# Splitting the query staging on the SP queue into a store to DRAM and a later load into the stacked layout

A Trainium2 kernel in raw Bass, reviewed for correctness before it was run.

## The reference

~~~python
import numpy as np
import jax
import jax.numpy as jnp
def _softmax(x, axis=-1):
    return jax.nn.softmax(x, axis=axis)
def _gelu(x):
    return jax.nn.gelu(x, approximate=True)
def _silu(x):
    return jax.nn.silu(x)
def _sigmoid(x):
    return jax.nn.sigmoid(x)
def _layernorm(x, axis=-1, eps=1e-05):
    m = jnp.mean(x, axis=axis, keepdims=True)
    v = jnp.var(x, axis=axis, keepdims=True)
    return (x - m) / jnp.sqrt(v + eps)
def _scatter_add(tgt, idx, src, axis=0):
    return tgt.at[idx].add(src)
def _segment_sum(src, seg, n):
    return jax.ops.segment_sum(src, seg, n)
kernel_name = 'mk_decoder_postln_d1_seqx_r8_92580d'
def setup_inputs(seed: int=0):
    np.random.seed(seed)
    _w = jnp.asarray
    def _rec_inputs():
        import jax
        import jax.numpy as jnp
        _rk = jax.random.key(seed)
        x = -0.0002928 + 1 * jax.random.normal(jax.random.fold_in(_rk, 1), (32, 56, 128), jnp.float32)
        _lenS = 56 - jax.random.randint(jax.random.fold_in(_rk, 7), (32,), 0, max(1, 56 // 4) + 1, jnp.int32)
        _lenS2 = 1500 - jax.random.randint(jax.random.fold_in(_rk, 8), (32,), 0, max(1, 1500 // 4) + 1, jnp.int32)
        _ctx_1024P = jax.random.normal(jax.random.fold_in(_rk, 11), (32, 16, 128), jnp.float32)
        _ctx_1024c = jax.random.dirichlet(jax.random.fold_in(_rk, 511), 0.3 * jnp.ones((16,), jnp.float32), (32, 1500))
        _ctx_1024t = jnp.einsum('bsk,bkd->bsd', _ctx_1024c, _ctx_1024P)
        _ctx_1024t = _ctx_1024t * jax.lax.rsqrt(jnp.mean(jnp.square(_ctx_1024t)) + 1e-12) * 0.953939
        ctx_1024 = -1.39393e-06 + 0.999914 * (_ctx_1024t + 0.3 * jax.random.normal(jax.random.fold_in(_rk, 611), (32, 1500, 128), jnp.float32))
        return (x, ctx_1024)
    x, ctx_1024 = _rec_inputs()
    def _L0_attn_setup():
        import jax, jax.numpy as jnp
        import numpy as np
        DIM = 128
        HEADS = 16
        HEAD_DIM = DIM // HEADS
        FEAT = 32
        B, N = (4, 512)
        def _elu1(x):
            return jnp.where(x > 0, x + 1.0, jnp.exp(x))
        key = jax.random.key(seed)
        k_x, k_qkv, k_proj, k_wo, k_bo = jax.random.split(key, 5)
        x = jax.random.normal(k_x, (B, N, DIM), dtype=jnp.float32)
        w_qkv = jax.random.normal(k_qkv, (DIM, 3 * DIM), dtype=jnp.float32) * (1.0 / np.sqrt(DIM))
        proj_matrix = jax.random.normal(k_proj, (HEADS, HEAD_DIM, FEAT), dtype=jnp.float32) * (1.0 / np.sqrt(HEAD_DIM))
        w_out = jax.random.normal(k_wo, (DIM, DIM), dtype=jnp.float32) * (1.0 / np.sqrt(DIM))
        b_out = jax.random.normal(k_bo, (DIM,), dtype=jnp.float32) * 0.01
        return {'x': x, 'w_qkv': w_qkv, 'proj_matrix': proj_matrix, 'w_out': w_out, 'b_out': b_out}
    _L0_attn_all = _L0_attn_setup()
    _L0_attn_in = {k: v for k, v in _L0_attn_all.items() if k in ('w_qkv', 'proj_matrix', 'w_out', 'b_out')}
    del _L0_attn_all
    def _L0_xattn_setup():
        import jax, jax.numpy as jnp
        import numpy as np
        import math
        B, S, D, H = (2, 256, 128, 16)
        DK = D // H
        key = jax.random.key(seed)
        ks = jax.random.split(key, 11)
        s = 1.0 / math.sqrt(D)
        return {'q': jax.random.normal(ks[0], (B, S, D), jnp.float32), 'k': jax.random.normal(ks[1], (B, S, D), jnp.float32), 'v': jax.random.normal(ks[2], (B, S, D), jnp.float32), 'Wq': jax.random.normal(ks[3], (D, D), jnp.float32) * s, 'bq': jax.random.normal(ks[4], (D,), jnp.float32) * s, 'Wk': jax.random.normal(ks[5], (D, D), jnp.float32) * s, 'bk': jax.random.normal(ks[6], (D,), jnp.float32) * s, 'Wv': jax.random.normal(ks[7], (D, D), jnp.float32) * s, 'bv': jax.random.normal(ks[8], (D,), jnp.float32) * s, 'Wo': jax.random.normal(ks[9], (D, D), jnp.float32) * s, 'bo': jax.random.normal(ks[10], (D,), jnp.float32) * s}
    _L0_xattn_all = _L0_xattn_setup()
    _L0_xattn_in = {k: v for k, v in _L0_xattn_all.items() if k in ('Wq', 'bq', 'Wk', 'bk', 'Wv', 'bv', 'Wo', 'bo')}
    del _L0_xattn_all
    def _L0_ffn_setup():
        import jax, jax.numpy as jnp
        import numpy as np
        B, S, D_MODEL, D_FF = (4, 256, 128, 512)
        def _quantum_transform(hidden, theta, w_real, w_imag):
            imag = w_imag * jnp.sin(theta + hidden * 0.1)
            quantum_phase = jnp.cos(theta) * w_real + jnp.sin(theta) * w_imag
            return hidden + quantum_phase * imag * 0.1
        key = jax.random.key(seed)
        ks = jax.random.split(key, 8)
        return {'x': jax.random.normal(ks[0], (B, S, D_MODEL), dtype=jnp.float32), 'W1': jax.random.normal(ks[1], (D_MODEL, D_FF), dtype=jnp.float32) * (1.0 / np.sqrt(D_MODEL)), 'b1': jnp.zeros((D_FF,), dtype=jnp.float32), 'quantum_phases': jax.random.normal(ks[2], (D_FF,), dtype=jnp.float32) * (2.0 * np.pi), 'quantum_weights_real': jax.random.normal(ks[3], (D_FF,), dtype=jnp.float32) * 0.1, 'quantum_weights_imag': jax.random.normal(ks[4], (D_FF,), dtype=jnp.float32) * 0.1, 'W2': jax.random.normal(ks[5], (D_FF, D_MODEL), dtype=jnp.float32) * (1.0 / np.sqrt(D_FF)), 'b2': jnp.zeros((D_MODEL,), dtype=jnp.float32)}
    _L0_ffn_all = _L0_ffn_setup()
    _L0_ffn_in = {k: v for k, v in _L0_ffn_all.items() if k in ('W1', 'b1', 'quantum_phases', 'quantum_weights_real', 'quantum_weights_imag', 'W2', 'b2')}
    del _L0_ffn_all
    return {'x': x, 'ctx_1024': ctx_1024, 'L0_attn_w_qkv': _L0_attn_in['w_qkv'], 'L0_attn_proj_matrix': _L0_attn_in['proj_matrix'], 'L0_attn_w_out': _L0_attn_in['w_out'], 'L0_attn_b_out': _L0_attn_in['b_out'], 'L0_xattn_Wq': _L0_xattn_in['Wq'], 'L0_xattn_bq': _L0_xattn_in['bq'], 'L0_xattn_Wk': _L0_xattn_in['Wk'], 'L0_xattn_bk': _L0_xattn_in['bk'], 'L0_xattn_Wv': _L0_xattn_in['Wv'], 'L0_xattn_bv': _L0_xattn_in['bv'], 'L0_xattn_Wo': _L0_xattn_in['Wo'], 'L0_xattn_bo': _L0_xattn_in['bo'], 'L0_ffn_W1': _L0_ffn_in['W1'], 'L0_ffn_b1': _L0_ffn_in['b1'], 'L0_ffn_quantum_phases': _L0_ffn_in['quantum_phases'], 'L0_ffn_quantum_weights_real': _L0_ffn_in['quantum_weights_real'], 'L0_ffn_quantum_weights_imag': _L0_ffn_in['quantum_weights_imag'], 'L0_ffn_W2': _L0_ffn_in['W2'], 'L0_ffn_b2': _L0_ffn_in['b2']}
def reference(x, ctx_1024, L0_attn_w_qkv, L0_attn_proj_matrix, L0_attn_w_out, L0_attn_b_out, L0_xattn_Wq, L0_xattn_bq, L0_xattn_Wk, L0_xattn_bk, L0_xattn_Wv, L0_xattn_bv, L0_xattn_Wo, L0_xattn_bo, L0_ffn_W1, L0_ffn_b1, L0_ffn_quantum_phases, L0_ffn_quantum_weights_real, L0_ffn_quantum_weights_imag, L0_ffn_W2, L0_ffn_b2):
    import jax
    import jax.numpy as jnp
    def _L0_attn_ref(x, w_qkv, proj_matrix, w_out, b_out):
        import jax, jax.numpy as jnp
        import numpy as np
        DIM = 128
        HEADS = 16
        HEAD_DIM = DIM // HEADS
        FEAT = 32
        B, N = (4, 512)
        def _elu1(x):
            return jnp.where(x > 0, x + 1.0, jnp.exp(x))
        b, n, d = x.shape
        h, hd = (HEADS, HEAD_DIM)
        qkv = x @ w_qkv
        q, k, v = jnp.split(qkv, 3, axis=-1)
        to_heads = lambda t: t.reshape(b, n, h, hd).transpose(0, 2, 1, 3)
        q, k, v = (to_heads(q), to_heads(k), to_heads(v))
        q_proj = _elu1(jnp.einsum('bhnd,hdf->bhnf', q, proj_matrix))
        k_proj = _elu1(jnp.einsum('bhnd,hdf->bhnf', k, proj_matrix))
        kv = jnp.einsum('bhnf,bhnd->bhfd', k_proj, v)
        attn = jnp.einsum('bhnf,bhfd->bhnd', q_proj, kv)
        k_sum = k_proj.sum(axis=2)
        z = 1.0 / (jnp.einsum('bhnf,bhf->bhn', q_proj, k_sum) + 1e-08)
        attn = attn * z[..., None]
        out = attn.transpose(0, 2, 1, 3).reshape(b, n, d)
        return out @ w_out + b_out
    def _L0_xattn_ref(q, k, v, Wq, bq, Wk, bk, Wv, bv, Wo, bo):
        import jax, jax.numpy as jnp
        import numpy as np
        import math
        B, S, D, H = (2, 256, 128, 16)
        DK = D // H
        bs = q.shape[0]
        qh = (q @ Wq.T + bq).reshape(bs, -1, H, DK).transpose(0, 2, 1, 3)
        kh = (k @ Wk.T + bk).reshape(bs, -1, H, DK).transpose(0, 2, 1, 3)
        vh = (v @ Wv.T + bv).reshape(bs, -1, H, DK).transpose(0, 2, 1, 3)
        scores = jnp.einsum('bhqd,bhkd->bhqk', qh, kh) / math.sqrt(DK)
        attn = jax.nn.softmax(scores, axis=-1)
        out = jnp.einsum('bhqk,bhkd->bhqd', attn, vh)
        concat = out.transpose(0, 2, 1, 3).reshape(bs, -1, D)
        return concat @ Wo.T + bo
    def _L0_ffn_ref(x, W1, b1, quantum_phases, quantum_weights_real, quantum_weights_imag, W2, b2):
        import jax, jax.numpy as jnp
        import numpy as np
        B, S, D_MODEL, D_FF = (4, 256, 128, 512)
        def _quantum_transform(hidden, theta, w_real, w_imag):
            imag = w_imag * jnp.sin(theta + hidden * 0.1)
            quantum_phase = jnp.cos(theta) * w_real + jnp.sin(theta) * w_imag
            return hidden + quantum_phase * imag * 0.1
        hidden = jnp.einsum('bsd,df->bsf', x, W1) + b1
        q = _quantum_transform(hidden, quantum_phases, quantum_weights_real, quantum_weights_imag)
        act = jax.nn.relu(q)
        return jnp.einsum('bsf,fd->bsd', act, W2) + b2
    x = _layernorm(x + _L0_attn_ref(x, L0_attn_w_qkv, L0_attn_proj_matrix, L0_attn_w_out, L0_attn_b_out), axis=-1)
    x = _layernorm(x + _L0_xattn_ref(x, ctx_1024, ctx_1024, L0_xattn_Wq, L0_xattn_bq, L0_xattn_Wk, L0_xattn_bk, L0_xattn_Wv, L0_xattn_bv, L0_xattn_Wo, L0_xattn_bo), axis=-1)
    x = _layernorm(x + _L0_ffn_ref(x, L0_ffn_W1, L0_ffn_b1, L0_ffn_quantum_phases, L0_ffn_quantum_weights_real, L0_ffn_quantum_weights_imag, L0_ffn_W2, L0_ffn_b2), axis=-1)
    return x
_drawn_inputs = setup_inputs
def setup_inputs(seed=0):
    import zlib
    import numpy as np
    out = dict(_drawn_inputs(seed))
    spreads = {'L0_ffn_b1': (0.0, 0.1), 'L0_ffn_b2': (0.0, 0.1)}
    factors = {'L0_attn_proj_matrix': 3.079,
     'L0_attn_b_out': 6.353,
     'L0_xattn_bq': 3.242,
     'L0_xattn_bk': 64.0,
     'L0_ffn_quantum_phases': 8.0,
     'L0_ffn_quantum_weights_real': 34.796,
     'L0_ffn_quantum_weights_imag': 8.0}
    for name, (base, spread) in spreads.items():
        noise = np.random.default_rng([zlib.crc32(name.encode()), seed]).standard_normal(out[name].shape)
        drawn = base * np.exp(spread * noise) if base else spread * noise
        out[name] = jnp.asarray(drawn.astype(out[name].dtype))
    for name, factor in factors.items():
        out[name] = (out[name] * factor).astype(out[name].dtype)
    return out
~~~

## The kernel before

This version passed the check below.

Parts that the change does not touch are left out, as marked.

~~~python
from contextlib import ExitStack
import numpy as np
import concourse.bass as bass
from concourse import mybir
F32 = mybir.dt.float32
F16 = mybir.dt.float16
ALU = mybir.AluOpType
ACT = mybir.ActivationFunctionType
AX = mybir.AxisListType
P = 128
B, N, D = 32, 56, 128
S = 1500
H, HD = 16, 8
FEAT = 32
FF = 512
SLOT = 64
QUADS = B // 8
QT = 8 * SLOT
G = 4
GC = 4 * N
HQ = H * N
KP = 125
KT = S // KP
KC = 3
CH = S // KC
MB = HQ // P
NM = MB * KC
HALF = P // 2
PAIR = 2 * N
PART = 2 * HD
SHIFT = 64.0
SHIFTS = float(np.full(2, SHIFT, np.float16).view(np.float32)[0])
PBUF = 4
RING = 4
RING_AT = 3
KVW = 33
SCALE = float(HD) ** -0.5
EPS = 1e-5
ROUND = 1.5 * 2.0 ** 23
INV2PI = float(1.0 / (2.0 * np.pi))
TWO_PI_BELOW = 6.283185
# ... lines 42 to 44 left out
PACK = {}
# ... lines 46 to 52 left out
PACKW = _at
PACK_FIRST = PACK["WkT"][0]
# ... lines 55 to 57 left out
def words(t):
    return t[:, :, :].rearrange("p g n -> p (g n)").bitcast(F32)
def settle(engine, counter):
    engine.nop().then_inc(counter, 1)
STORE_ORDER = (0, 1, 3, 2)
END_SLOT = 3
END_UNITS = {2: "T", 4: "Z", 5: "Y"}
X2T_STEPS = (2, 4, 6)
FBUF = 4
PROJECT_LAG = 5
AHEAD = 2
ROOT_UNIT = 4
EARLY_M = 7
U1_SHIFT = 3
PAIR_KINDS = ("T", "Z", "Y")
VW = 48
M_ORDER = ((3, 0), (0, 0), (1, 0), (4, 0), (5, 0), (2, 0), (6, 0), (0, 1), (1, 1), (4, 1), (5, 1), (2, 1),
           (6, 1), (3, 1), (0, 2), (4, 2), (3, 2), (1, 2), (5, 2), (2, 2), (6, 2))
PAIRS = (8, 14, 17, 19, 2, 5)
SHARED = MB // 2
PLAN = ((("M1", "M1", "M1", "K2"), ("M1",), ("M1",)),
# ... lines 79 to 83 left out
O_COPY = (0, 1)
# ... lines 85 to 102 left out
def ring_slots():
    rounds = [[unit for step in unit_plan(u) for part in step for unit in part] for u in range(2)]
    return [{unit: (k + u * U1_SHIFT) % RING for k, unit in enumerate(units)} for u, units in enumerate(rounds)]
def left_in_ring(slots, u, s1, s2, before):
    left = {}
# ... lines 108 to 117 left out
def build(nc, ctx_dram, x_dram, pack_dram, out_dram):
    with ExitStack() as stack:
        pack = stack.enter_context(nc.sbuf_tensor("pack", [P, PACKW], F32))
# ... lines 121 to 130 left out
        for name, shape in (("b2_all", [P, P]), ("x_all", [P, QUADS, 4 * D]),
                            ("u_bias", [P, 4]), ("s_coef", [P, 4])):
            shared[name] = stack.enter_context(nc.sbuf_tensor(name, shape, F32))
        psum = stack.enter_context(nc.psum_tensor("psum", [P, 8, 512], F32))
        shared["psum"], shared["banks"] = psum, [psum[:, i, :] for i in range(8)]
        decoder_block(nc, ctx_dram, x_dram, pack_dram, out_dram, shared)
def ln_stats(dve, src, stats, mv, sems, q):
# ... lines 138 to 141 left out
    dve.wait_ge(stats_done, q + 1)
    settle(dve, settled)
    for p in range(4):
        last = dve.bn_aggr(mv[:, p, :], stats[:, p, :])
# ... lines 146 to 152 left out
def decoder_block(nc, ctx_dram, x_dram, pack_dram, out_dram, m):
# ... lines 154 to 158 left out
    with ExitStack() as stack:
        def sb(name, shape, dt=F32):
            return stack.enter_context(nc.sbuf_tensor(name, shape, dt))
        def sem(name):
            return stack.enter_context(nc.semaphore(name))
# ... lines 164 to 173 left out
        xres = sb("xres", [P, 4 * D])
        xT = sb("xT", [P, QT])
        e_buf = sb("e_buf", [P, 4, 512])
        kf = sb("kf", [P, 4, H * FEAT])
        qf = sb("qf", [P, G, QT])
        v_s = sb("v_s", [P, 4 * G, 2, KVW])
        kvn = sb("kvn", [P, 2, 2, 8, 32])
        kvd = sb("kvd", [P, 2, 2, 8, 32])
        den = sb("den", [P, QT])
        rden = sb("rden", [P, QT])
        aT = sb("aT", [P, QT])
        xr = sb("xr", [P, 4 * D])
        x1 = sb("x1", [P, 4 * D])
        x1T = sb("x1T", [P, QT])
        qh = sb("qh", [P, B * SLOT], F16)
        ql = sb("ql", [P, B * SLOT], F16)
        q_stack = sb("q_stack", [P, G, B * SLOT], F16)
        stats, mv = sb("stats", [P, 4, 6]), sb("mv", [P, 4, 2])
        std, rstd = sb("std", [P, 4]), sb("rstd", [P, 4])
        ang = sb("ang", [P, 8, 4])
        theta_r = sb("theta_r", [P, 4])
        pack_first, pack_rest, x_zeroed = sem("pack_first"), sem("pack_rest"), sem("x_zeroed")
        x_first, x_rest, consts = sem("x_first"), sem("x_rest"), sem("consts")
        v_zeros, v_ones, c_zeroed = sem("v_zeros"), sem("v_ones"), sem("c_zeroed")
        fold_ps, fold_sb, row_ps, row_done = sem("fold_ps"), sem("fold_sb"), sem("row_ps"), sem("row_done")
        split_hi, split_done = sem("split_hi"), sem("split_done")
        c_step, turns_in, sin_done = sem("c_step"), sem("turns_in"), sem("sin_done")
        xq_ready, xres_ready, xT_ps, xT_sb = sem("xq_ready"), sem("xres_ready"), sem("xT_ps"), sem("xT_sb")
        feat_ps, feat_act, feat_done = sem("feat_ps"), sem("feat_act"), sem("feat_done")
        v_ps, v_sb, kv_ps, kv_sb = sem("v_ps"), sem("v_sb"), sem("kv_ps"), sem("kv_sb")
        at_ps, den_done, rden_done, aT_done = sem("at_ps"), sem("den_done"), sem("rden_done"), sem("aT_done")
        yo_ps, xr_done = sem("yo_ps"), sem("xr_done")
        ln1_stats, ln1_var, ln1_std, ln1_rstd = sem("ln1_stats"), sem("ln1_var"), sem("ln1_std"), sem("ln1_rstd")
        x1_done, x1_kept = sem("x1_done"), sem("x1_kept")
        x1T_ps, x1T_sb, q_ps, qh_done, ql_done = (sem("x1T_ps"), sem("x1T_sb"), sem("q_ps"), sem("qh_done"),
                                                  sem("ql_done"))
        q_stored, q_stacked, k_stored = sem("q_stored"), sem("q_stacked"), sem("k_stored")
        q_dram = nc.dram_tensor("q_halves", (2, P, B * SLOT), F16, kind="Internal").ap()
        k_dram = nc.dram_tensor("k_halves", (2, 2, P, S), F16, kind="Internal").ap()
        sp_settled, pool_settled, dve_settled = sem("sp_settled"), sem("pool_settled"), sem("dve_settled")
        mask_kv = w("maskKV").rearrange("p (e a c) -> p e a c", e=1, a=1).to_broadcast([P, 2, 8, 32])
        x_view = x_dram.rearrange("(a e) n d -> e n a d", e=2)
        c_in = sb("c_in", [P, 2, S])
        c_hl = sb("c_hl", [P, 2, 2, S + 4], F16)
        kh = [sb(f"kh{i}", [P, S], F16) for i in range(2)]
        kl = [sb(f"kl{i}", [P, S], F16) for i in range(2)]
        k32 = sb("k32", [P, S])
        k_stack = [sb(f"k_stack{i}", [P, G, S + 4], F16) for i in range(2)]
        q_diag = [sb(f"q_diag{i}", [P, HQ // 2], F16) for i in range(2)]
        q_max = [sb(f"q_max{i}", [P, HQ], F16) for i in range(2)]
        v_ext = [sb(f"v_ext{i}", [P, KT * G * VW + 8]) for i in range(2)]
        probs = sb("probs", [P, PBUF, HQ])
        mx = sb("mx", [P, NM])
        mrow = sb("mrow", [P, MB])
        m16, mT = sb("m16", [P, MB], F16), sb("mT", [MB, P], F16)
        ident16 = sb("ident16", [P, P], F16)
        o_sb = sb("o_sb", [P, 4, 2, SLOT])
        r_tok = sb("r_tok", [P, 4, G])
        o_tok = sb("o_tok", [P, P])
        oT = sb("oT", [P, P])
        c_loaded, c_hi, c_split = [sem("c_loaded0"), sem("c_loaded1")], sem("c_hi"), sem("c_split")
        ready = {k: sem(f"unit_{k}") for k in "KVMXTZY"}
        k32_done, kh_done, kl_done, v_done, mx_done = sem("k32_done"), sem("kh_done"), sem("kl_done"), sem("v_done"), sem("mx_done")
        m_fold, m_cast, m_ready, m_placed = sem("m_fold"), sem("m_cast"), sem("m_ready"), sem("m_placed")
        qd_ready, qm_ready, k_stacked = sem("qd_ready"), sem("qm_ready"), sem("k_stacked")
        s_ready, p_ready, pv_done = sem("s_ready"), sem("p_ready"), sem("pv_done")
        o_copied, r_inv, o_ready, y_added = sem("o_copied"), sem("r_inv"), sem("o_ready"), sem("y_added")
        oT_done, bv_ready, c_row_ps, c_row = sem("oT_done"), sem("bv_ready"), sem("c_row_ps"), sem("c_row")
        init, o_zeroed = sem("init"), sem("o_zeroed")
        INIT = 2 + 4
        relu_buf = probs[:, :, :].rearrange("p b n -> p (b n)")[:, 0:4 * 512].rearrange("p (u n) -> p u n", u=4)
        x2T = kf
        hid = [qf, probs[:, :, :].rearrange("p b n -> p (b n)")[:, 0:G * QT].rearrange("p (g n) -> p g n", g=G)]
        turns = e_buf
        whole = c_in[:, :, :].rearrange("p b n -> p (b n)")[:, 0:FBUF * QT].rearrange("p (f n) -> p f n", n=QT)
        sine, z = (t[:, :, :].rearrange("p g n -> p (g n)").bitcast(F32)[:, 0:FBUF * QT].rearrange(
            "p (f n) -> p f n", f=FBUF) for t in k_stack)
        stats_f, mv_f = sb("stats_f", [P, 4 * QUADS, 6]), sb("mv_f", [P, 2, 4 * QUADS, 2])
        std_f, rstd_f = sb("std_f", [P, 2, 4 * QUADS]), sb("rstd_f", [P, 2, 4 * QUADS])
        ln_stats_done, ln_var, ln_std, ln_rstd = ([sem(f"ln{k}_{what}") for k in (2, 3)]
                                                  for what in ("stats", "var", "std", "rstd"))
        x2_done, x2T_ps, x2T_sb, x2b_done, h_ps = (sem("x2_done"), sem("x2T_ps"), sem("x2T_sb"), sem("x2b_done"),
                                                   sem("h_ps"))
        turns_ready, whole_ready, frac_ready, sine_ready = (sem("turns_ready"), sem("whole_ready"),
                                                            sem("frac_ready"), sem("sine_ready"))
        z_ready, hid_ready, f_ps, y_done, out_ready, stored = (sem("z_ready"), sem("hid_ready"), sem("f_ps"),
                                                               sem("y_done"), sem("out_ready"), sem("stored"))
        UNITS = QUADS * G
        LAST = QUADS - 1
        W1, W2 = w("W1"), w("W2").rearrange("p (g n) -> p g n", g=G)
        out_view = out_dram.rearrange("(q p e) n d -> q e n p d", q=QUADS, e=2)
        X2T_BANK, F_BANKS = banks[5], (banks[4], banks[7])
        scores = banks[0:RING_AT]
        ring = banks[RING_AT:RING_AT + RING]
        O = banks[7]
        PER = {"K1": KC, "K2": KC, "V": KC, "M1": NM, "M2": NM, "X": 1, "T": 1, "Z": 1, "Y": 1}
        DONE = {"K1": k32_done, "K2": k32_done, "V": v_done, "M1": mx_done, "M2": mx_done, "X": m_ready, "T": o_ready, "Z": oT_done,
                "Y": y_added}
        with nc.Block() as block:
            @block.sync
            def _(sp):
                sp.dma_start(pack[:, 0:PACK_FIRST], pack_dram[:, 0:PACK_FIRST]).then_inc(pack_first, 16)
                sp.wait_ge(x_zeroed, 1)
                for e in range(2):
                    sp.dma_start(x_pairs[SLOT * e:SLOT * e + N, 0:4, :], x_view[e, :, 0:4, :]
                                 ).then_inc(x_first, 16)
                sp.dma_start(pack[:, PACK_FIRST:], pack_dram[:, PACK_FIRST:]).then_inc(pack_rest, 16)
                for e in range(2):
                    sp.dma_start(x_pairs[SLOT * e:SLOT * e + N, 4:, :], x_view[e, :, 4:, :]
                                 ).then_inc(x_rest, 16)
                def load(n, buf):
                    src = ctx_dram[bass.ds(n, 1), :, :].rearrange("o d s -> d (o s)")
                    sp.dma_start(c_in[:, buf, :], src).then_inc(c_loaded[buf], 16)
                load(0, 0)
                load(1, 1)
                def stack_q(q):
                    sp.wait_ge(ql_done, q + 1)
                    settle(sp, sp_settled)
                    wait_past(sp, q_stacked, q * 128)
                    if not isinstance(q, int):
                        settle(sp, sp_settled)
                    for part, values in enumerate((qh, ql)):
                        sp.dma_start(q_dram[part, :, bass.ds(q * QT, QT)], values[:, bass.ds(q * QT, QT)]
                                     ).then_inc(q_stored, 16)
                    sp.wait_ge(q_stored, q * 32 + 32)
                    settle(sp, sp_settled)
                    for c, part in enumerate((0, 1, 0, 0)):
                        for half in range(2):
                            to, rows = HALF * half + PART * c, slice(HALF * half, HALF * half + HALF)
                            sp.dma_start(q_stack[to:to + PART, :, bass.ds(q * QT, QT)],
                                         q_dram[part, rows, bass.ds(q * QT, QT)].rearrange("(g p) n -> p g n", p=PART)
                                         ).then_inc(q_stacked, 16)
                sp.wait_ge(c_split, KC)
                load(2, 0)
                sp.wait_ge(c_split, 2 * KC)
                load(3, 1)
                stack_q(0)
                with sp.Fori(1, QUADS - 1) as q:
                    stack_q(q)
                def store_k(n, u):
                    sp.wait_ge(kl_done, (n + 1) * KC)
                    settle(sp, sp_settled)
                    wait_past(sp, k_stacked, (n - 1) * 96)
                    settle(sp, sp_settled)
                    for part, values in enumerate((kh[u], kl[u])):
                        sp.dma_start(k_dram[u, part, :, :], values[:, :]).then_inc(k_stored, 16)
                def load_k(n, u):
                    if not isinstance(n, int) or n > 1:
                        sp.wait_ge(s_ready, (n - 1) * 2 * KT)
                        settle(sp, sp_settled)
                    sp.wait_ge(k_stored, n * 32 + 32)
                    settle(sp, sp_settled)
                    for c, part in enumerate((0, 0, 1)):
                        for half in range(2):
                            to, rows = HALF * half + PART * c, slice(HALF * half, HALF * half + HALF)
                            sp.dma_start(k_stack[u][to:to + PART, :, 0:S],
                                         k_dram[u, part, rows, :].rearrange("(g p) s -> p g s", p=PART)
                                         ).then_inc(k_stacked, 16)
                def place_m(n, u):
                    sp.wait_ge(qd_ready, n + 1)
                    settle(sp, sp_settled)
                    sp.wait_ge(m_ready, n + 1)
                    settle(sp, sp_settled)
                    for half in range(2):
                        row = HALF * half + 3 * PART
                        whole, part = slice(4 * half, 4 * half + 3), slice(HALF * half, HALF * half + HALF)
                        at = HALF * half
                        sp.dma_start(q_diag[u][row:row + 1, at:at + 3 * P].rearrange("o (r c) -> o r c", c=P),
                                     mT[whole, :]).then_inc(m_placed, 16)
                        at = 3 * P * (1 - half)
                        sp.dma_start(q_diag[u][row:row + 1, at:at + HALF], mT[3:4, part]).then_inc(m_placed, 16)
                sp.wait_ge(init, INIT)
                store_k(0, 0)
                load_k(0, 0)
                place_m(0, 0)
                store_k(1, 1)
                def body(b, u, s2, s1, load4):
                    if s2:
                        load_k(b + 1, 1 - u)
                        place_m(b + 1, 1 - u)
                    if load4:
                        sp.wait_ge(c_split, (b + 3) * KC)
                        settle(sp, sp_settled)
                        load(b + 4, u)
                    if s1:
                        store_k(b + 2, u)
                body(0, 0, True, True, True)
                stack_q(QUADS - 1)
                body(1, 1, True, True, True)
                with sp.Fori(1, (B - 4) // 2) as i:
                    for u in range(2):
                        body(i * 2 + u, u, True, True, True)
                for b in range(B - 4, B):
                    body(b, b % 2, b + 1 < B, b + 2 < B, b + 4 < B)
                for count, q in enumerate(STORE_ORDER):
                    sp.wait_ge(out_ready, count + 1)
                    for e in range(2):
                        sp.dma_start(out_view[q, e, :, :, :],
                                     x_all[SLOT * e:SLOT * e + N, q, :].rearrange("r (p d) -> r p d", p=4)
                                     ).then_inc(stored, 16)
                sp.wait_ge(stored, QUADS * 32)
            @block.gpsimd
            def _(pool):
                pool.memset(x_all[:, :, :], 0.0).then_inc(x_zeroed, 1)
                for t, value in ((ones, 1.0), (minus_half, -0.5), (eps_z, 1e-8)):
                    pool.memset(t[:], value).then_inc(consts, 1)
                for t in v_ext:
                    pool.memset(t[:, :], 1.0).then_inc(init, 1)
                def x_quad(q):
                    return x_all[:, bass.ds(q, 1), :].rearrange("p o n -> p (o n)")
                def copy_x(q):
                    if isinstance(q, int) and q == 0:
                        pool.wait_ge(x_first, 32)
                    else:
                        pool.wait_ge(x_rest, 32)
                        pool.wait_ge(xT_ps, q)
                        settle(pool, pool_settled)
                    nc.gpsimd.tensor_copy(xq[:, :], x_quad(q)).then_inc(xq_ready, 1)
                def add_b_out(q):
                    if isinstance(q, int) and q == 0:
                        pool.wait_ge(row_done, 2)
                    else:
                        pool.wait_ge(xr_done, q)
                        settle(pool, pool_settled)
                    nc.gpsimd.tensor_tensor(
                        xres[:, :].rearrange("p (a d) -> p a d", a=4), x_quad(q).rearrange("p (a d) -> p a d", a=4),
                        b_all[:, :].rearrange("p (o d) -> p o d", o=1).to_broadcast([P, 4, D]),
                        ALU.add).then_inc(xres_ready, 1)
                def root(q):
                    pool.wait_ge(ln1_var, q + 1)
                    settle(pool, pool_settled)
                    nc.gpsimd.tensor_scalar(std[:, :], mv[:, :, 1], EPS, None, ALU.add).then_inc(ln1_std, 1)
                    pool.wait_ge(ln1_std, q + 1)
                    nc.gpsimd.tensor_tensor(rstd[:, :], std[:, :], minus_half[:, 0:4], ALU.pow).then_inc(ln1_rstd, 1)
                def root_f(k, lo, hi, count):
                    pool.wait_ge(ln_var[k], count)
                    nc.gpsimd.tensor_scalar(std_f[:, k, lo:hi], mv_f[:, k, lo:hi, 1], EPS, None, ALU.add
                                            ).then_inc(ln_std[k], 1)
                    pool.wait_ge(ln_std[k], 1 if lo == 0 else 2)
                    nc.gpsimd.tensor_tensor(rstd_f[:, k, lo:hi], std_f[:, k, lo:hi], minus_half[:, lo:hi], ALU.pow
                                            ).then_inc(ln_rstd[k], 1)
                def keep_x1(q):
                    pool.wait_ge(x1_done, q + 1)
                    pool.wait_ge(xres_ready, q + 1)
                    settle(pool, pool_settled)
                    nc.gpsimd.tensor_tensor(
                        x_quad(q).rearrange("p (a d) -> p a d", a=4), x1[:, :].rearrange("p (a d) -> p a d", a=4),
                        c_all[:, :].rearrange("p (o d) -> p o d", o=1).to_broadcast([P, 4, D]),
                        ALU.add).then_inc(x1_kept, 1)
                def split(n, buf, half, i):
                    if i == 0:
                        wait_past(pool, ready["V"], (n - 1) * KC)
                        if not isinstance(n, int):
                            settle(pool, pool_settled)
                        pool.wait_ge(c_loaded[buf], half * 16 + 16)
                        settle(pool, pool_settled)
                    keys = slice(i * CH, (i + 1) * CH)
                    nc.gpsimd.tensor_copy(c_hl[:, buf, 0, keys], c_in[:, buf, keys]).then_inc(c_hi, 1)
                    pool.wait_ge(c_hi, n * KC + i + 1)
                    nc.gpsimd.tensor_tensor(c_hl[:, buf, 1, keys], c_in[:, buf, keys], c_hl[:, buf, 0, keys],
                                            ALU.subtract).then_inc(c_split, 1)
                def kcast(n, i, u):
                    if i == 0:
                        wait_past(pool, ready["M"], (n - 1) * NM)
                        wait_past(pool, k_stored, (n - 1) * 32)
                        if not isinstance(n, int):
                            settle(pool, pool_settled)
                    pool.wait_ge(k32_done, n * KC + i + 1)
                    settle(pool, pool_settled)
                    nc.gpsimd.tensor_copy(kh[u][:, i * CH:(i + 1) * CH], k32[:, i * CH:(i + 1) * CH]).then_inc(kh_done, 1)
                def ksub(n, i, u):
                    pool.wait_ge(kh_done, n * KC + i + 1)
                    keys = slice(i * CH, (i + 1) * CH)
                    nc.gpsimd.tensor_tensor(kl[u][:, keys], k32[:, keys], kh[u][:, keys],
                                            ALU.subtract).then_inc(kl_done, 1)
                def diag_q(n, u):
                    if not isinstance(n, int) or n > 1:
                        pool.wait_ge(s_ready, (n - 1) * 2 * KT)
                        settle(pool, pool_settled)
                    q = q_stack[:, :, bass.ds(n * SLOT, N)].rearrange("p g (o n) -> p g o n", o=1)
                    nc.gpsimd.tensor_tensor(
                        q_diag[u][:, :].rearrange("p (g h n) -> p g h n", g=G, h=2),
                        q.to_broadcast([P, G, 2, N]),
                        w("maskQ").rearrange("p (o h e) -> p o h e", o=1, e=1).to_broadcast([P, G, 2, N]),
                        ALU.mult).then_inc(qd_ready, 1)
                def max_q(n, u):
                    if not isinstance(n, int) or n > 1:
                        pool.wait_ge(ready["M"], (n - 1) * NM)
                        settle(pool, pool_settled)
                    q = qh[:, bass.ds(n * SLOT, N)].rearrange("p (o n) -> p o n", o=1)
                    nc.gpsimd.tensor_tensor(
                        q_max[u][:, :].rearrange("p (h n) -> p h n", h=H), q.to_broadcast([P, H, N]),
                        w("maskM").rearrange("p (h o) -> p h o", o=1).to_broadcast([P, H, N]),
                        ALU.mult).then_inc(qm_ready, 1)
# ... lines 468 to 499 left out
                for i in range(KC):
                    kcast(1, i, 1)
                    ksub(1, i, 1)
                def body(b, pair, u, s1, s2, fresh=False):
                    if s1 and not fresh:
                        split(b + 2, u, pair + 1, 0)
# ... lines 506 to 518 left out
                for b in range(2):
                    body(b, 0, b, True, True, b == 0)
                pool.wait_ge(q_stacked, 128 * QUADS)
                with pool.Fori(1, B // 2 - 1) as i:
                    for u in range(2):
                        body(i * 2 + u, i, u, True, True)
                for b in range(B - 2, B):
                    body(b, b // 2, b % 2, False, b + 1 < B)
                def add_b2(q):
                    pool.wait_ge(x2T_ps, q + 1)
# ... lines 529 to 545 left out
            def _(act):
                for i, dst in enumerate((wqp, wkp)):
                    act.wait_ge(fold_ps, i + 1)
                    nc.scalar.copy(dst[:, :], banks[2 + i]).then_inc(fold_sb, 1)
# ... lines 550 to 578 left out
                def q_hi(q):
                    act.wait_ge(q_ps, q + 1)
                    nc.scalar.activation(qh[:, bass.ds(q * QT, QT)], banks[1], ACT.Identity,
                                         bias=w("bq")).then_inc(qh_done, 1)
                def exp(b, t):
# ... lines 584 to 626 left out
                for i in range(KC):
                    k_copy(1, i, banks[early_bank("K1", i)])
                def body(b, u, s1, s2):
                    def copies(units):
                        for kind, i in units:
# ... lines 632 to 638 left out
                            if kind == "K2" and s1:
                                k_copy(b + 2, i, bank)
                    for m, (one, two, three) in enumerate(plans[u]):
                        exp(b, 2 * m)
                        if not s2 and 2 * m in X2T_STEPS:
# ... lines 644 to 650 left out
                for b in range(2):
                    body(b, b % 2, True, True)
                with act.Fori(1, B // 2 - 1) as i:
                    for u in range(2):
                        body(i * 2 + u, u, True, True)
                body(B - 2, 0, False, True)
                body(B - 1, 1, False, False)
                def turn(k):
                    act.wait_ge(h_ps, k + 1)
# ... lines 660 to 673 left out
            def _(pe):
                pe.wait_ge(pack_first, 16)
                for i, name in enumerate(("wqT", "wkT")):
                    nc.tensor.matmul(banks[2 + i], w(name), w("proj"), start=True, stop=True).then_inc(fold_ps, 1)
                pe.wait_ge(consts, 3)
# ... lines 679 to 683 left out
                def x_T(q):
# ... lines 685 to 687 left out
                    last.then_inc(xT_ps, 1)
                def values(q):
                    pe.wait_ge(xT_sb, q + 1)
                    for p in range(4):
# ... lines 692 to 742 left out
                def front(q, back, ahead):
                    values(q)
                    for u in range(5):
                        features(q, u)
# ... lines 747 to 774 left out
                def unit(kind, i, n, u, bank, before):
                    release(before)
                    if kind in ("K1", "K2"):
                        pe.wait_ge(c_split, n * KC + i + 1)
                        for k, (wt, part) in enumerate(((WkH, 0), (WkH, 1), (WkL, 0))):
                            last = nc.tensor.matmul(bank[:, 0:CH], wt[:, :], c_hl[:, u, part, i * CH:(i + 1) * CH],
                                                    start=(k == 0), stop=(k == 2))
                    elif kind == "V":
                        if i == 0:
                            pe.wait_ge(c_split, (n + 1) * KC)
                        for j in range(4):
                            at = (4 * i + j) * KP
                            for k, (part, wt) in enumerate(((0, WvH), (1, WvH), (0, WvL))):
                                last = nc.tensor.matmul(bank[:, j * P:(j + 1) * P], c_hl[:, u, part, at:at + P],
                                                        wt[:, :], start=(k == 0), stop=(k == 2))
                    elif kind in ("M1", "M2"):
# ... lines 791 to 848 left out
                def of_batch(kind, b, pair):
                    return {"K2": b + 2, "M2": b + 2, "T": pair - 1, "Z": pair - 1, "Y": pair - 1}.get(kind, b + 1)
                def body(b, pair, u, s1, s2, before, held):
                    held = dict(held)
                    def go(units):
                        for kind, i in units:
                            if active(kind, s1, s2, before):
# ... lines 856 to 859 left out
                                held[slot] = (kind, i, n)
                    for m, (one, two, three) in enumerate(plans[u]):
                        score(b, 2 * m, u)
                        if not s2 and 2 * m in X2T_STEPS:
# ... lines 864 to 933 left out
                early("M1", 1, range(EARLY_M))
                pe.wait_ge(ql_done, QUADS)
                pe.wait_ge(o_zeroed, 1)
                body(0, 0, 0, True, True, False, {s: held[RING_AT + s] for s in range(RING)})
                body(1, 0, 1, True, True, True, held_by(0, 0, 0, True, True, False))
                with pe.Fori(1, B // 2 - 1) as i:
                    body(i * 2, i, 0, True, True, True, held_by(i * 2 - 1, i - 1, 1, True, True, True))
                    body(i * 2 + 1, i, 1, True, True, True, held_by(i * 2, i, 0, True, True, True))
                last = B // 2 - 1
                body(B - 2, last, 0, False, True, True, held_by(B - 3, last - 1, 1, True, True, True))
                body(B - 1, last, 1, False, False, True, held_by(B - 2, last, 0, False, True, True))
                pe.wait_ge(p_ready, B * 2 * KT)
                for k in range(UNITS + PROJECT_LAG):
# ... lines 947 to 955 left out
            def _(dve):
# ... lines 957 to 994 left out
                def q_lo(q):
                    dve.wait_ge(qh_done, q + 1)
                    dve.scalar_tensor_tensor(ql[:, bass.ds(q * QT, QT)], banks[1], w("bq"),
                                             qh[:, bass.ds(q * QT, QT)], ALU.add, ALU.subtract).then_inc(ql_done, 1)
                def attend(q):
                    dve.wait_ge(den_done, q + 1)
# ... lines 1001 to 1064 left out
                def normalise_o(pair, bank):
# ... lines 1066 to 1070 left out
                    r = r_tok[:, :, :].rearrange("p (a h) (j o) -> p a h j o", h=2, o=1)
                    values = bank.rearrange("p (a h j c) -> p a h j c", a=2, h=2, j=G)
                    for h in range(2):
                        at = HD + HD * h
                        last = dve.tensor_tensor(to[:, :, h, :, :], values[:, :, h, :, at:at + HD],
                                                 r[:, :, h, :, :].to_broadcast([P, 2, G, HD]), ALU.mult)
                    last.then_inc(o_ready, 1)
# ... lines 1078 to 1080 left out
                def add_y(pair, bank):
                    dve.wait_ge(ready["Y"], pair + 1)
                    xs = x_pairs[:, bass.ds(pair, 1), :].rearrange("p o d -> p (o d)")
                    dve.tensor_tensor(xs, bank[:, 0:D], xs, ALU.add).then_inc(y_added, 1)
                def o_copy(b, u):
# ... lines 1086 to 1124 left out
                early = range(4 * LAST)
                def body(b, pair, u, s1, s2, before):
                    def reduce(units):
                        for kind, i in units:
# ... lines 1129 to 1143 left out
                            if kind == "Y" and before:
                                add_y(pair - 1, bank)
                    for m, parts in enumerate(plans[u]):
                        if (m, -1) == O_COPY and before and s2:
                            o_copy(b - 1, 1 - u)
                        for part, units in enumerate(parts):
                            reduce(units)
                            if (m, part) == O_COPY and before and s2:
                                o_copy(b - 1, 1 - u)
                for b in range(2):
                    body(b, 0, b, True, True, b > 0)
                with dve.Fori(1, B // 2 - 1) as i:
                    for u in range(2):
                        body(i * 2 + u, i, u, True, True, True)
                body(B - 2, B // 2 - 1, 0, False, True, True)
                o_copy(B - 2, 0)
                invert_std(0, early, 1)
                for q in range(LAST):
                    normalised(0, q).then_inc(x2_done, 1)
                body(B - 1, B // 2 - 1, 1, False, False, True)
                def rounded(k):
                    dve.wait_ge(turns_ready, k + 1)
# ... lines 1166 to 1216 left out
def pack_inputs(i):
    t = {name: np.zeros((P, width), np.float32) for name, (_, width) in PACK.items()}
    f = {k: np.asarray(v) for k, v in i.items()}
    part = np.arange(P)
    t["ident"][part, part] = 1
    wqkv = f["L0_attn_w_qkv"]
    t["wqT"][:], t["wkT"][:], t["wv"][:] = wqkv[:, 0:D].T, wqkv[:, D:2 * D].T, wqkv[:, 2 * D:]
# ... lines 1224 to 1230 left out
    for h in range(2):
        t["maskQ"][(part % HALF // HD % 2 == h) & (part % HALF < 3 * PART), h] = 1
    for h in range(H):
        t["maskM"][part // HD == h, h] = 1
    t["W1"][:] = f["L0_ffn_W1"]
    t["W2"][:] = f["L0_ffn_W2"].reshape(4, P, D).transpose(1, 0, 2).reshape(P, 4 * D)
    for name, key in (("bq", "L0_xattn_bq"), ("bk", "L0_xattn_bk"), ("bv", "L0_xattn_bv")):
        t[name][:, 0] = f[key]
    for name, key in (("b1", "L0_ffn_b1"), ("theta", "L0_ffn_quantum_phases"),
                      ("wr", "L0_ffn_quantum_weights_real"), ("wi", "L0_ffn_quantum_weights_imag")):
        t[name][:] = f[key].reshape(4, P).T
    for n, key in enumerate(("L0_attn_b_out", "L0_xattn_bo", "L0_ffn_b2")):
        t["rows"][0, n * P:(n + 1) * P] = f[key]
    return np.ascontiguousarray(np.concatenate([t[name] for name in PACK], axis=1))
def kernel(**inputs):
# ... lines 1246 to 1250 left out
    drams = [nc.dram_tensor(name, a.shape, F32, kind="ExternalInput").ap() for name, a in arrays.items()]
    out = nc.dram_tensor("out", (B, N, D), F32, kind="ExternalOutput").ap()
# ... lines 1253 to 1255 left out
~~~

## The change

The split halves of the query projection travel from SBUF to `q_dram` and back into `q_stack` in a different partition layout. The change separates the outbound DMAs (`store_q`) from the inbound ones (`stack_q`), so that a store need not wait for the previous quad's loads. For the last quad, the SP queue serves a whole batch step (`body(1, ...)`) between the two, instead of standing idle for the store's round trip.

~~~diff
--- before.py
+++ after.py
@@ -285,19 +285,20 @@
                     src = ctx_dram[bass.ds(n, 1), :, :].rearrange("o d s -> d (o s)")
                     sp.dma_start(c_in[:, buf, :], src).then_inc(c_loaded[buf], 16)
                 load(0, 0)
                 load(1, 1)
+                def store_q(q):
+                    sp.wait_ge(ql_done, q + 1)
+                    settle(sp, sp_settled)
+                    for part, values in enumerate((qh, ql)):
+                        sp.dma_start(q_dram[part, :, bass.ds(q * QT, QT)], values[:, bass.ds(q * QT, QT)]
+                                     ).then_inc(q_stored, 16)
                 def stack_q(q):
-                    sp.wait_ge(ql_done, q + 1)
+                    sp.wait_ge(q_stored, q * 32 + 32)
                     settle(sp, sp_settled)
                     wait_past(sp, q_stacked, q * 128)
                     if not isinstance(q, int):
                         settle(sp, sp_settled)
-                    for part, values in enumerate((qh, ql)):
-                        sp.dma_start(q_dram[part, :, bass.ds(q * QT, QT)], values[:, bass.ds(q * QT, QT)]
-                                     ).then_inc(q_stored, 16)
-                    sp.wait_ge(q_stored, q * 32 + 32)
-                    settle(sp, sp_settled)
                     for c, part in enumerate((0, 1, 0, 0)):
                         for half in range(2):
                             to, rows = HALF * half + PART * c, slice(HALF * half, HALF * half + HALF)
                             sp.dma_start(q_stack[to:to + PART, :, bass.ds(q * QT, QT)],
@@ -306,10 +307,12 @@
                 sp.wait_ge(c_split, KC)
                 load(2, 0)
                 sp.wait_ge(c_split, 2 * KC)
                 load(3, 1)
+                store_q(0)
                 stack_q(0)
                 with sp.Fori(1, QUADS - 1) as q:
+                    store_q(q)
                     stack_q(q)
                 def store_k(n, u):
                     sp.wait_ge(kl_done, (n + 1) * KC)
                     settle(sp, sp_settled)
@@ -357,10 +360,11 @@
                         load(b + 4, u)
                     if s1:
                         store_k(b + 2, u)
                 body(0, 0, True, True, True)
+                store_q(QUADS - 1)
+                body(1, 1, True, True, True)
                 stack_q(QUADS - 1)
-                body(1, 1, True, True, True)
                 with sp.Fori(1, (B - 4) // 2) as i:
                     for u in range(2):
                         body(i * 2 + u, u, True, True, True)
                 for b in range(B - 4, B):
~~~

## The check

The check is the build for the chip, then a run in the instruction-level simulator with its race detector on. The run must end, and the outputs must be finite and agree with the reference within bounds. The ways it can end:

A. it passes
B. a data race: two accesses to the same memory (SBUF, PSUM or DRAM) that nothing orders, a PSUM bank conflict among them
C. a semaphore race: a wait that different increments can meet, or an increment or clear that is not ordered with a wait and can change what the wait sees
D. deadlock or hang: instructions wait on each other for ever, whether the build finds the cycle, the simulator stops, or the run times out
E. NaN or inf turns up in an output or on the way
F. wrong values: finite, but they differ from the reference by more than the check allows
G. a read of memory that was never written or still holds another tile's data, or an access out of bounds
H. the build refuses the kernel: no space, an operand or instruction that the hardware rules do not allow, or a check of the builder such as low-precision accumulation
I. the chip stops the program with an error

## The review, before the run

**Possible deadlock through the later `stack_q(QUADS - 1)`.** This place deserves the least trust. Pool stops at `pool.wait_ge(q_stacked, 128 * QUADS)` after its own `body(0)` and `body(1)`. SP now reaches the last 128 increments only after SP `body(1)`. A cycle needs an SP wait in `body(1)` that only Pool work past that line can meet. The SP waits, with numbers:

- `load_k(2, 0)` needs `s_ready` 24, which is PE's scores of batch 0, and `k_stored` 96, which comes from SP's own `store_k(2, 0)`.
- `place_m(2, 0)` needs `qd_ready` 3 and `m_ready` 3. Pool's `diag_q(2)` waits only for `s_ready` 24. Part of Pool's body is left out. Its `s2 = b + 1 < B` flag and SP's `place_m(b + 1, ...)` put `diag_q(b + 1)` in Pool's `body(b)`. X is a `b + 1` unit by `of_batch`, so it falls in PE's `body(1)`.
- The context load needs `c_split` 12, from `split(3)`. The visible `split(b + 2, u, pair + 1, 0)` puts it in Pool's `body(1)`, and its input `load(3, 1)` was issued before the loop.
- `store_k(3, 1)` needs `kl_done` 12 and `k_stacked` 192. The prelude does `kcast(1)` and `ksub(1)`, so Pool's `body(1)` does batch 3. That needs `ready["M"]` 42 and `k_stored` 64, both already available.

Everything comes from Pool's first two bodies or from PE, ACT and DVE work of the same steps. No visible wait on those three engines names `q_stacked`. SP then reaches `stack_q(3)`, Pool's count becomes 512, and the loop starts.

**`q_stored` counts.** Each `store_q` gives 2 × 16 = 32. The waits are 32, 64, 96 and 128. SP passes each wait before it issues the next store, so no later DMA can fill an earlier wait. The DMA page of the Trainium skill warns of exactly that for DMAs sharing a semaphore. Nothing increments `q_stored` during SP `body(1)`.

**`q_stacked` counts.** Each `stack_q` gives 8 × 16 = 128. `wait_past(sp, q_stacked, q * 128)` still precedes the loads that increment the same semaphore, at 128, 256 and 384, so Pool's waits cannot be met by mixed increments. For the integer `q = 3` there is no `settle` after this wait, and eight DMAs follow it. SP issues in order, and the passing version has the same form in `sp.wait_ge(x_zeroed, 1)` followed by two DMAs.

**`q_dram`.** The order dropped is between the loads of quad q-1 and the store of quad q. The store of quad 1 writes columns 512 to 1023 while quad 0's loads may still read columns 0 to 511. These are disjoint 1 KiB runs of each row. The two final output DMAs per quad already run unordered on interleaved DRAM blocks, so strided neighbours are not expected to be reported. Within one quad, `sp.wait_ge(q_stored, q * 32 + 32)` plus `settle` orders the read after the write.

**`qh` and `ql`.** `store_q` still waits for `ql_done` q+1, and `q_lo` itself waits for `qh_done`. Each quad owns its columns and no visible code rewrites them. The last store may therefore stay in flight through SP `body(1)`; Pool's `max_q` only reads `qh`.

**`q_stack`.** Quad 3 covers batches 24 to 31, which are read only after Pool's wait for 512. Pool's early `diag_q` reads touch batches below 8, in quad 0. The previous version let only the last of those reads, `diag_q(2)`, overlap quad 3's loads.

**Other checks.**
- Loop trips: quad 0 is straight-line, quads 1 and 2 run in `Fori(1, QUADS - 1)`, and quad 3 is separate. Each is stored and loaded once.
- The number of `settle` increments per quad is unchanged.
- Slices, dtypes, partition ranges and allocations are identical, so numerics, initialisation and space do not change.

Chances: A 92%, B 3%, C 1%, D 3%, E 0%, F 0.5%, G 0.2%, H 0.2%, I 0.1%.

Forecast: A.

## The result

The version passed the check. It also gave the right result on a Trainium2 chip.

## An earlier try

An earlier version of this change deadlocked:

~~~text
DeadlockException: Deadlock detected!
simulate(): machine quiescent with 42 timeline(s) still parked — deadlock:
  core 0 I-1044: parked on SemWait { wait: SyncWait { sync_type: semaphore, id: 141, ant_name: Some("x1T_ps"), wait_mode: sem_ge_imm, wait_value: Some(4), wait_reg: None }, receive_overhead_ns: 8 }
  core 0 I-1046: parked on DeviceAcquire { device: Engine { engine: Activation, component: WAIT_STAGE }, role: OTHER, parts: DeviceParts { mask: 65535, mode: 0 } }
  core 0 I-1048: parked on DeviceAcquire { device: Engine { engine: Activation, component: WAIT_STAGE }, role: OTHER, parts: DeviceParts { mask: 65535, mode: 0 } }
  core 0 I-1050: parked on DeviceAcquire { device: Engine { engine: Activation, component: WAIT_STAGE }, role: OTHER, parts: DeviceParts { mask: 65535, mode: 0 } }
  core 0 I-175: parked on SemWait { wait: SyncWait { sync_type: semaphore, id: 170, ant_name: Some("m_ready"), wait_mode: sem_ge_imm, wait_value: Some(1), wait_reg: None }, receive_overhead_ns: 0 }
  core 0 I-2283: parked on DeviceAcquire { device: Engine { engine: PE, component: WAIT_STAGE }, role: OTHER, parts: DeviceParts { mask: 65535, mode: 0 } }
[cut]
~~~

From that version to this one:

~~~diff
--- before.py
+++ after.py
@@ -298,18 +298,22 @@
                     wait_past(sp, q_stacked, q * 128)
                     if not isinstance(q, int):
                         settle(sp, sp_settled)
                     for c, part in enumerate((0, 1, 0, 0)):
                         for half in range(2):
                             to, rows = HALF * half + PART * c, slice(HALF * half, HALF * half + HALF)
                             sp.dma_start(q_stack[to:to + PART, :, bass.ds(q * QT, QT)],
                                          q_dram[part, rows, bass.ds(q * QT, QT)].rearrange("(g p) n -> p g n", p=PART)
                                          ).then_inc(q_stacked, 16)
+                sp.wait_ge(c_split, KC)
+                load(2, 0)
+                sp.wait_ge(c_split, 2 * KC)
+                load(3, 1)
                 store_q(0)
                 stack_q(0)
                 with sp.Fori(1, QUADS - 1) as q:
                     store_q(q)
                     stack_q(q)
                 def store_k(n, u):
                     sp.wait_ge(kl_done, (n + 1) * KC)
                     settle(sp, sp_settled)
                     wait_past(sp, k_stacked, (n - 1) * 96)
~~~

## Which parts matter

Each of these was run through the same check:

- the change without its part at lines 295 to 299 (from `for part, values in enumerate((qh, ql)):`) of the kernel before: failed with a data race ("RaceCondition: Single-core race (core 0) / READ(q_halves) without proper synchronization with prior op WRITE(q_halves) that updates q_stored to 48, but this READ only waited on q_stored >= 32. Both are SDMA packets (numbered per (queue, engine) ring, over the whole run, in the order their producers registered them): prior is packets on HWDGE queue of SP (qSPDynamicHW) engines 0,1,2,3,4,5,6,7,8,9,10,11,12,13,14,15 (#12 on engine 0); current is packets on HWDGE queue of SP (qSPDynamicHW) engines 0,1,2,3,4,5,6,7,8,9,10,11,12,13,14,15 (#14 on engine 0): the ")
- the change without its part at lines 310 to 312 (from `stack_q(0)`) of the kernel before: deadlocked ("DeadlockException: Deadlock detected! / simulate(): machine quiescent with 24 timeline(s) still parked — deadlock: /   core 0 I-1030: parked on SemWait { wait: SyncWait { sync_type: semaphore, id: 129, ant_name: Some("at_ps"), wait_mode: sem_ge_imm, wait_value: Some(4), wait_reg: None }, receive_overhead_ns: 8 }")

## Why

The result is a pass, and the review forecast A. One earlier try and two runs with a part left out show some of the lines that carry it.

**Reading `q_dram` after the store.** `store_q` issues two DMAs, each adding 16 to `q_stored`. `stack_q` begins with `sp.wait_ge(q_stored, q * 32 + 32)`, so the totals 32, 64, 96 and 128 each mean that every store so far has landed. SP passes each wait before it issues the next store, so no later DMA can help fill it.

The run that left the stores inside `stack_q` shows how narrow this is. `store_q(0)` brings the count to 32. `stack_q(0)` then issues two more stores, and its old `sp.wait_ge(q_stored, q * 32 + 32)` still asks for 32, which is already there. The first repeated store is the one that "updates q_stored to 48", and the read "only waited on q_stored >= 32". Removing the old stores is therefore part of correctness.

**The new calls.** Leaving out `store_q(0)` and `store_q(q)` gave a deadlock. In code order the waiter is `stack_q(0)` at its `q_stored` wait. The only store left is `store_q(QUADS - 1)`, which stands later on the same queue, so SP can never reach it. The one printed park is on `at_ps` at 4. The steps from SP to that park lie in omitted lines.

**The context loads.** By the diff, the earlier try lacked only the two `c_split` waits with `load(2, 0)` and `load(3, 1)`. Printed lines alone show a cycle:
- Pool's `body(1)` calls `split(3, 1, 1, 0)`, which waits for `c_loaded[1]` at 32.
- `load(1, 1)` gives only 16 of these. The next load into that buffer is `load(5, 1)` in SP's `body(1)`.
- In code order that load stands behind `sp.wait_ge(c_split, (b + 3) * KC)`, which is 12 and needs `split(3)`.

The machine stopped sooner. The park on `m_ready` at 1 fits `place_m(0, 0)`, the only printed line with that wait, which precedes both bodies. `split(2)` is the likely first victim, because `fresh` keeps it out of Pool's `body(0)` and it too would need a second load, into buffer 0. The lines that would confirm this are left out, and the list of parks is cut.

**The later `stack_q(QUADS - 1)`.** SP's `body(1)` now precedes the last 128 of `q_stacked`, and Pool waits for 512 before its loop. The order is sound only if SP's `body(1)` needs nothing from Pool's loop. The pass settles this for waits such as `qd_ready` 3 and `c_split` 12: SP reached the end, so both were met before Pool's loop could start.

A further delay, past SP's `Fori`, should break it. SP's `body(2)` would wait for `qd_ready` 4, which comes from a `diag_q(3)` that appears to lie in Pool's loop. Not run.

**Disjoint columns.** A store may now run beside the previous quad's loads. Both use `bass.ds(q * QT, QT)` with different `q`, so they touch different columns, and the race detector reported nothing.

**What the evidence does not settle.** No run isolates the move of `stack_q(QUADS - 1)`. No timing is printed, so whether the change saves time is open.

## On a chip

The result states that this version also gave the right result on a Trainium2 chip, so that much was run. A simulator pass alone does not show that real DMA timing respects the order; that rests on waiting for the full `q_stored` count, which the skill page on DMA names as the point at which all data has landed. Nothing shown gives the speed on the chip or the number of chip runs.

## The review in hindsight

The forecast was right. The deciding step was to list each SP wait inside `body(1)` with its number and look for one that only Pool work after `pool.wait_ge(q_stacked, 128 * QUADS)` could meet. The pass confirms that there is none.

The remark that "its input `load(3, 1)` was issued before the loop" named a link that the earlier try had cut, with a deadlock. The review's count, 32 for each quad against waits of 32, 64, 96 and 128, is what failed in the run that kept the stores in `stack_q`: there quad 0 issued 64 while its wait still asked for 32.

One sentence is inaccurate: "Nothing increments `q_stored` during SP `body(1)`." The two DMAs of `store_q(QUADS - 1)` are issued just before that body, and their own increments may land during it. The fitting claim is that no other store that increments `q_stored` is issued there, so the wait for 128 can be met only by those two DMAs and the earlier ones. The conclusion stands.

## What to carry to other kernels

When one step on a DMA queue is split into a store and a later load, check at least three things: the store is called for every index, the old store is gone, and the wait counts every increment up to the last store that the load depends on, with no later DMA able to help fill it. Here a duplicated store left the old wait already satisfied, and the detector reported a race. When code on an in-order queue is moved or rewritten, also check that unrelated transfers standing between the moved lines survive; here, losing two context loads deadlocked the kernel.
